# A change to a kernel

A Trainium2 kernel in raw Bass for eight cores. Each change is traced through the code before it is run; then its result is given, and at the end why.

## The inputs

From the reference program:

~~~python
kernel_name = 'mk_seq_postln_d1_jaxref_1024_1702a1'
def setup_inputs(seed: int = 0):
    np.random.seed(seed)
    _w = jnp.asarray
    def _L0_attn_setup():
        import jax, jax.numpy as jnp
        import numpy as np
        NUM_HEADS = 16
        key = jax.random.key(seed)
        ks = jax.random.split(key, 5)
        B, L, D = (2, 2048, 1024)
        x = jax.random.normal(ks[0], (B, L, D), dtype=jnp.float32)
        s = 1.0 / np.sqrt(D)
        Wqkv_w = jax.random.normal(ks[1], (3 * D, D), dtype=jnp.float32) * s
        Wqkv_b = jax.random.normal(ks[2], (3 * D,), dtype=jnp.float32) * 0.01
        out_w = jax.random.normal(ks[3], (D, D), dtype=jnp.float32) * s
        out_b = jax.random.normal(ks[4], (D,), dtype=jnp.float32) * 0.01
        return {'x': x, 'Wqkv_w': Wqkv_w, 'Wqkv_b': Wqkv_b, 'out_w': out_w, 'out_b': out_b}
    _L0_attn_in = _L0_attn_setup()
    def _L0_ffn_setup():
        import jax, jax.numpy as jnp
        import numpy as np
        DIM = 1024
        HIDDEN = 3072
        SCALE = 1.0 / 127.0
        def _dequant(w_int, dtype):
            return w_int.astype(dtype) * jnp.asarray(SCALE, dtype)
        key = jax.random.key(seed)
        k_x, k_g, k_u, k_d = jax.random.split(key, 4)
        x = jax.random.normal(k_x, (4, 2048, DIM), dtype=jnp.float32)
        w_gate = jax.random.randint(k_g, (HIDDEN, DIM), -127, 128, dtype=jnp.int32)
        w_up = jax.random.randint(k_u, (HIDDEN, DIM), -127, 128, dtype=jnp.int32)
        w_down = jax.random.randint(k_d, (DIM, HIDDEN), -127, 128, dtype=jnp.int32)
        return {'x': x, 'w_gate': w_gate, 'w_up': w_up, 'w_down': w_down}
    _L0_ffn_in = _L0_ffn_setup()
    _d = {
        "L0_attn_x": _L0_attn_in["x"],
        "L0_attn_Wqkv_w": _L0_attn_in["Wqkv_w"],
        "L0_attn_Wqkv_b": _L0_attn_in["Wqkv_b"],
        "L0_attn_out_w": _L0_attn_in["out_w"],
        "L0_attn_out_b": _L0_attn_in["out_b"],
        "L0_ffn_w_gate": _L0_ffn_in["w_gate"],
        "L0_ffn_w_up": _L0_ffn_in["w_up"],
        "L0_ffn_w_down": _L0_ffn_in["w_down"],
    }
    _x0 = _d["L0_attn_x"]
    _d["L0_attn_x"] = jax.random.normal(jax.random.fold_in(jax.random.key(seed), 1), (16, 2048, 1024), dtype=_x0.dtype)
    del _x0
    return _d
~~~

## The kernel

This version passes the check below.

~~~python
import contextlib
import numpy as np
import concourse.bass as bass
import concourse.mybir as mybir
from concourse.bass_utils import run_bass_kernel_spmd
F32 = mybir.dt.float32
BF16 = mybir.dt.bfloat16
I32 = mybir.dt.int32
AF = mybir.ActivationFunctionType
ALU = mybir.AluOpType
P = 128
D = 1024
DC = D // P
H3 = 3072
H3C = H3 // P
HEADS = 16
L = 2048
SEQS = 2
CHUNKS = SEQS * L // P
TILES = CHUNKS // 4
SCALE_K = 0.125
SQ = 1.0 / 127.0
EPS = 1e-5
SC, YO, ST, TR = 2, 4, 6, 7
SEMAPHORES = (
    "const", "cols", "bias", "wo", "xf0", "xf1", "xr0", "xr1", "tm0", "tm1", "fm0", "fm1",
    "wqk0", "wqk1", "wqk2", "wqk3", "wqk4", "wqk5", "wqk6", "wqk7", "wv0", "wv1",
    "cv2", "cv3", "cv4", "cv5", "cvd",
    "pair0", "pair1", "pair2", "pair3", "pair4", "pair5",
    "wd0", "wd1", "wd2", "wd3", "wd4", "wd5", "wd6",
    "lf0", "lf1", "lt0", "lt1", "lt2", "lt3", "out0", "out1", "out2",
    "proj", "kev", "qev", "vev", "kscale", "sc", "mask", "y", "yev", "S", "Sev", "kT", "ktev",
    "op", "xob", "res", "sq", "mean", "var", "sqrt", "rstd", "ln", "x1T", "x1ev",
    "g", "u", "silu", "h", "dn",
)
def at_slot(h):
    return 8 * (h // 8) + 4 * (h % 2) + (h % 8) // 2
def s_evacs(G):
    return G - G // 16
def gu_bank(f, hc):
    if f == 0 and hc < 12:
        return 0
    return 4 * (f % 2) + 2 * (hc % 2)
def dn_bank(f, cc):
    side = f % 2 if cc >= 2 else 1 - f % 2
    return 4 * side + 2 * (cc % 2)
WD_LOADS = [(0, 4), (4, 8), (8, 12), (12, 16), (16, 19), (19, 21), (21, 24)]
WD_OF = [i for i, (a, b) in enumerate(WD_LOADS) for _ in range(a, b)]
def build_core_program():
    nc = bass.Bass("TRN2", target_bir_lowering=False, dynamic_dma_scratch_size=8192)
    x_h = nc.dram_tensor("x", [SEQS * L, D], F32, kind="ExternalInput").ap()
    xT_h = nc.dram_tensor("xT", [TILES, P, DC, 512], F32, kind="ExternalInput").ap()
    wqk_h = nc.dram_tensor("wqk", [8, P, DC * 256], F32, kind="ExternalInput").ap()
    wv_h = nc.dram_tensor("wv", [2, P, DC * 512], F32, kind="ExternalInput").ap()
    cols_h = nc.dram_tensor("cols", [P, 16], F32, kind="ExternalInput").ap()
    vb_h = nc.dram_tensor("vb", [1, D], F32, kind="ExternalInput").ap()
    wo_h = nc.dram_tensor("wo", [P, DC * D], F32, kind="ExternalInput").ap()
    ob_h = nc.dram_tensor("ob", [1, D], F32, kind="ExternalInput").ap()
    wgu_h = nc.dram_tensor("wgu", [6, P, 8192], I32, kind="ExternalInput").ap()
    wd_h = nc.dram_tensor("wd", [P, H3C * D], I32, kind="ExternalInput").ap()
    out_h = nc.dram_tensor("out", [SEQS * L, D], F32, kind="ExternalOutput").ap()
    wgu_scr = nc.dram_tensor("wgu_scr", [4, P, 8192], BF16, kind="Internal").ap()
    wd_scr = nc.dram_tensor("wd_scr", [P, H3C * D], BF16, kind="Internal").ap()
    x1t_scr = nc.dram_tensor("x1t_scr", [CHUNKS, P, D], BF16, kind="Internal").ap()
    x1f_scr = nc.dram_tensor("x1f_scr", [CHUNKS, P, D], BF16, kind="Internal").ap()
    probe = nc.alloc_sbuf_tensor("_base_probe", [P, 4], F32)
    top = [nc.lookup_mloc(probe).addr]
    def put(name, shape, dtype, offset):
        return nc.alloc_sbuf_tensor_at(name, shape, dtype, offset=offset)
    def at(name, shape, dtype):
        o = (top[0] + 63) // 64 * 64
        n = 1
        for s in shape[1:]:
            n *= s
        top[0] = o + n * mybir.dt.size(dtype)
        return put(name, shape, dtype, o), o
    wqk, base = at("wqk_bf", [P, 8, DC, 256], BF16)
    wv, _ = at("wv_bf", [P, 2, DC, 512], BF16)
    pairs = [None, None]
    pairs += [put("wgu%d" % j, [P, 2, DC, 512], BF16, base + 16384 * (j - 2)) for j in (2, 3, 4)]
    pairs[0], _ = at("wgu0", [P, 2, DC, 512], BF16)
    pairs[1], _ = at("wgu1", [P, 2, DC, 512], BF16)
    wo, base = at("wo_bf", [P, DC, D], BF16)
    pairs.append(put("wgu5", [P, 2, DC, 512], BF16, base))
    qk0, h_base = at("qk0", [P, 16, 512], BF16)
    v0, _ = at("v0", [P, 4, D], BF16)
    h_fm = put("h_fm", [P, H3C, 512], BF16, h_base)
    v1, wd_base = at("v1", [P, 4, D], BF16)
    qk1, _ = at("qk1", [P, 16, 512], BF16)
    at_sb, _ = at("at_sb", [P, 2, HEADS, P], BF16)
    k_tm, _ = at("k_tm", [P, 2, D], BF16)
    y_fm, _ = at("y_fm", [P, DC, P], BF16)
    x1f, _ = at("x1f", [P, 2, D], BF16)
    S_sb, _ = at("S_sb", [P, 512], BF16)
    vb_bc, _ = at("vb_bc", [P, D], BF16)
    ob_bc, _ = at("ob_bc", [P, D], BF16)
    top[0] = wd_base + H3C * D * 2
    wd = put("wd_bf", [P, H3C, D], BF16, wd_base)
    qk, v = (qk0, qk1), (v0, v1)
    x_fm, base = at("x_fm", [P, 2, DC, 512], BF16)
    x1_fm = put("x1_fm", [P, 2, 4, DC, P], BF16, base)
    h1f, _ = at("h1f", [P, 3, D], F32)
    xr, base = at("xr", [P, 2, D], F32)
    x1_in = put("x1_in", [P, 4, D], BF16, base)
    x1_tm, _ = at("x1_tm", [P, 2, D], BF16)
    silu_s, _ = at("silu_s", [P, 2, 512], BF16)
    sqs, _ = at("sqs", [P, D], BF16)
    ident, _ = at("ident", [P, P], BF16)
    mask, _ = at("mask", [P, P], BF16)
    cols, _ = at("cols_sb", [P, 16], F32)
    ones, _ = at("ones", [1, P], BF16)
    zeros, _ = at("zeros", [1, 512], BF16)
    eps, _ = at("eps", [P, 1], F32)
    stats, _ = at("stats", [P, 3, 8], F32)
    assert top[0] <= 229376, top[0]
    ps = nc.alloc_psum_tensor("ps", [P, 8, 512], F32)
    tr = ps[:, TR, :].bitcast(BF16)
    mask8 = mask[:].unsqueeze(1).to_broadcast([P, 8, P])
    def two(b):
        return ps[:, b:b + 2, :].rearrange("p a n -> p (a n)")
    with contextlib.ExitStack() as ctx:
        sem = {n: ctx.enter_context(nc.semaphore(n)) for n in SEMAPHORES}
        block = ctx.enter_context(nc.Block())
        @block.tensor
        def _(e):
            def projection(T, idx):
                b = idx % 2
                if idx == 0:
                    e.wait_ge(sem["xf%d" % (T % 2)], 16 * (T // 2 + 1))
                if T > 0 and idx < 2:
                    e.wait_ge(sem["vev"], 8 * T - 1 + idx)
                if idx < 16:
                    i = idx // 2
                    oc = i if b else 8 + i
                    if idx >= 2:
                        e.wait_ge(sem["qev" if b else "kev"], 8 * T + i)
                    if T == 0 and i % 2 == 0:
                        e.wait_ge(sem["wqk%d" % (oc // 2)], 16)
                    for kc in range(DC):
                        ins = e.matmul(ps[:, b, :], wqk[:, oc // 2, kc, (oc % 2) * P:(oc % 2 + 1) * P],
                                       x_fm[:, T % 2, kc, :], start=(kc == 0), stop=(kc == DC - 1))
                else:
                    s, n2 = (idx - 16) // 2, idx % 2
                    if idx < 18:
                        e.wait_ge(sem["qev" if b else "kev"], 8 * T + 8)
                        if T == 0:
                            e.wait_ge(sem["wv%d" % n2], 16)
                    else:
                        e.wait_ge(sem["vev"], 8 * T + idx - 17)
                    for kc in range(DC):
                        ins = e.matmul(ps[:, b, :], x_fm[:, T % 2, kc, s * P:(s + 1) * P],
                                       wv[:, n2, kc, :], start=(kc == 0), stop=(kc == DC - 1))
                ins.then_inc(sem["proj"], 1)
            def gate(f, hc):
                n = 24 * f + hc
                b = gu_bank(f, hc)
                if hc == 0:
                    e.wait_ge(sem["lf%d" % (f % 2)], 16 * (f // 2 + 1))
                if f == 0 and hc % 4 == 0:
                    e.wait_ge(sem["pair%d" % (hc // 4)], 16)
                if f == 0 and hc == 0:
                    e.wait_ge(sem["vev"], 8 * TILES - 1)
                elif f == 0 and hc <= 12:
                    e.wait_ge(sem["silu"], hc)
                elif f == 0 and hc == 13:
                    e.wait_ge(sem["mask"], 2 * CHUNKS)
                elif hc < 2:
                    e.wait_ge(sem["res"], CHUNKS + 4 * (f - 1) + hc + 1)
                else:
                    e.wait_ge(sem["silu"], n - 1)
                for kc in range(DC):
                    ins = e.matmul(ps[:, b, :], pairs[hc // 4][:, 0, kc, (hc % 4) * P:(hc % 4 + 1) * P],
                                   x1_fm[:, f % 2, :, kc, :], start=(kc == 0), stop=(kc == DC - 1))
                ins.then_inc(sem["g"], 1)
            def up(f, hc):
                n = 24 * f + hc
                b = gu_bank(f, hc) + 1
                if f == 0 and hc == 0:
                    e.wait_ge(sem["vev"], 8 * TILES)
                elif f == 0 and hc <= 12:
                    e.wait_ge(sem["h"], hc)
                elif hc >= 2 and not (f == 0 and hc == 13):
                    e.wait_ge(sem["h"], n - 1)
                for kc in range(DC):
                    ins = e.matmul(ps[:, b, :], pairs[hc // 4][:, 1, kc, (hc % 4) * P:(hc % 4 + 1) * P],
                                   x1_fm[:, f % 2, :, kc, :], start=(kc == 0), stop=(kc == DC - 1))
                ins.then_inc(sem["u"], 1)
            def fill(G, k):
                T, idx = G // 4, 6 * (G % 4) + k
                if T < TILES - 1:
                    projection(T + 1, idx)
                elif idx % 2 == 0:
                    gate(0, idx // 2)
                else:
                    up(0, idx // 2)
            def scores(G, half):
                T, c = G // 4, G % 4
                if c == 0 and half == 0:
                    e.wait_ge(sem["kev"], 8 * T + 8)
                    e.wait_ge(sem["qev"], 8 * T + 8)
                if 2 * G + half > 0:
                    e.wait_ge(sem["mask"], 2 * G + half)
                for h in range(8 * half, 8 * half + 8):
                    r0, q = 64 * (h % 2), (h % 8) // 2
                    ins = e.matmul(ps[:, SC + h % 2, q * P:(q + 1) * P],
                                   qk[T % 2][r0:r0 + 64, 8 + h // 2, c * P:(c + 1) * P],
                                   qk[T % 2][r0:r0 + 64, h // 2, c * P:(c + 1) * P],
                                   start=(q == 0), stop=(q == 3), skip_group_check=True)
                ins.then_inc(sem["sc"], 1)
            def attend(G):
                T, c, g = G // 4, G % 4, G % 16
                e.wait_ge(sem["mask"], 2 * G + 2)
                e.wait_ge(sem["vev"], 8 * T + 2 * c + 2)
                if G > 0:
                    e.wait_ge(sem["res"], G)
                for h in range(HEADS):
                    r0, pair = 64 * (h % 2), h // 2
                    ins = e.matmul(ps[r0:r0 + 64, YO + pair // 4, (pair % 4) * P:(pair % 4 + 1) * P],
                                   v[T % 2][:, c, h * 64:(h + 1) * 64], at_sb[:, G % 2, at_slot(h), :],
                                   start=(pair % 4 == 0), stop=(g == 0), skip_group_check=True)
                if g > 0:
                    e.wait_ge(sem["Sev"], s_evacs(G))
                    for h in range(HEADS):
                        r0, pair = 64 * (h % 2), h // 2
                        ins = e.matmul(ps[r0:r0 + 64, YO + pair // 4, (pair % 4) * P:(pair % 4 + 1) * P],
                                       S_sb[r0:r0 + 64, pair * 64:(pair + 1) * 64],
                                       qk[T % 2][r0:r0 + 64, pair, c * P:(c + 1) * P],
                                       start=False, stop=True, skip_group_check=True)
                ins.then_inc(sem["y"], 1)
            def update_state(G):
                T, c, g = G // 4, G % 4, G % 16
                if g == 15:
                    return
                e.wait_ge(sem["ktev"], G + 1)
                if g == 0:
                    if G > 0:
                        e.wait_ge(sem["Sev"], s_evacs(G - 1))
                    e.matmul(ps[:, ST, :], ones[0:1, :], zeros[0:1, :], start=True, stop=True,
                             skip_group_check=True)
                for h in range(HEADS):
                    r0, pair = 64 * (h % 2), h // 2
                    ins = e.matmul(ps[r0:r0 + 64, ST, pair * 64:(pair + 1) * 64],
                                   k_tm[:, G % 2, h * 64:(h + 1) * 64], v[T % 2][:, c, h * 64:(h + 1) * 64],
                                   start=False, stop=(g == 14), skip_group_check=True)
                ins.then_inc(sem["S"], 1)
            def out_projection(G):
                e.wait_ge(sem["yev"], G + 1)
                if G == 0:
                    e.wait_ge(sem["wo"], 16)
                for n2 in range(2):
                    for kc in range(DC):
                        ins = e.matmul(ps[:, YO + n2, :], y_fm[:, kc, :], wo[:, kc, n2 * 512:(n2 + 1) * 512],
                                       start=(kc == 0), stop=(kc == DC - 1))
                ins.then_inc(sem["op"], 1)
            def k_transposes(G):
                T, c = G // 4, G % 4
                if c == 0:
                    e.wait_ge(sem["kev"], 8 * T + 8)
                if G > 2:
                    e.wait_ge(sem["x1ev"], G - 2)
                for fc in range(DC):
                    ins = e.transpose(tr[:, fc * P:(fc + 1) * P], qk[T % 2][:, 8 + fc, c * P:(c + 1) * P], ident[:])
                ins.then_inc(sem["kT"], 1)
            def x1_transposes(G):
                e.wait_ge(sem["ln"], G + 1)
                e.wait_ge(sem["ktev"], min(G + 3, CHUNKS))
                if G > 0:
                    e.wait_ge(sem["x1ev"], G)
                for fc in range(DC):
                    ins = e.transpose(tr[:, fc * P:(fc + 1) * P], x1_tm[:, G % 2, fc * P:(fc + 1) * P], ident[:])
                ins.then_inc(sem["x1T"], 1)
            def down(f, cc):
                b = dn_bank(f, cc)
                n = CHUNKS + 4 * f + cc
                if cc >= 2:
                    e.wait_ge(sem["h"], 24 * f + 21 + cc)
                elif f > 0:
                    e.wait_ge(sem["res"], n - 1)
                elif cc == 0:
                    e.wait_ge(sem["res"], CHUNKS)
                else:
                    e.wait_ge(sem["x1ev"], CHUNKS)
                    e.wait_ge(sem["Sev"], s_evacs(CHUNKS - 1))
                for hc in range(H3C):
                    if cc == 0:
                        e.wait_ge(sem["h"], 24 * f + hc + 1)
                        if f == 0:
                            e.wait_ge(sem["wd%d" % WD_OF[hc]], 16)
                    for n2 in range(2):
                        ins = e.matmul(ps[:, b + n2, :], h_fm[:, hc, cc * P:(cc + 1) * P],
                                       wd[:, hc, n2 * 512:(n2 + 1) * 512],
                                       start=(hc == 0), stop=(hc == H3C - 1))
                ins.then_inc(sem["dn"], 1)
            e.wait_ge(sem["const"], 7)
            for idx in range(24):
                projection(0, idx)
                if idx == 18:
                    scores(0, 0)
                if idx == 20:
                    scores(0, 1)
                if idx == 22:
                    k_transposes(0)
            for G in range(CHUNKS):
                more = G + 1 < CHUNKS
                if more:
                    scores(G + 1, 0)
                fill(G, 0)
                attend(G)
                update_state(G)
                fill(G, 1)
                if more:
                    scores(G + 1, 1)
                fill(G, 2)
                out_projection(G)
                if more:
                    k_transposes(G + 1)
                fill(G, 3)
                if G > 0:
                    x1_transposes(G - 1)
                fill(G, 4)
                fill(G, 5)
            for hc in range(12, H3C):
                gate(0, hc)
                up(0, hc)
                if hc == 13:
                    x1_transposes(CHUNKS - 1)
            for f in range(TILES):
                for hc in range(H3C if f else 0):
                    gate(f, hc)
                    up(f, hc)
                for cc in range(4):
                    down(f, cc)
        @block.vector
        def _(e):
            def q_evacuation(T, i):
                e.wait_ge(sem["proj"], 24 * T + 2 * i + 2)
                e.tensor_scalar(qk[T % 2][:, i, :], ps[:, 1, :], 1.0, cols[:, i:i + 1],
                                ALU.mult, ALU.add).then_inc(sem["qev"], 1)
            def v_evacuation(T, j):
                e.wait_ge(sem["proj"], 24 * T + 16 + j + 1)
                s, n2 = j // 2, j % 2
                e.tensor_tensor(v[T % 2][:, s, n2 * 512:(n2 + 1) * 512], ps[:, n2, :],
                                vb_bc[:, n2 * 512:(n2 + 1) * 512], ALU.add).then_inc(sem["vev"], 1)
            def hidden(f, hc):
                n = 24 * f + hc
                e.wait_ge(sem["silu"], n + 1)
                e.wait_ge(sem["u"], n + 1)
                e.tensor_tensor(h_fm[:, hc, :], silu_s[:, n % 2, :], ps[:, gu_bank(f, hc) + 1, :],
                                ALU.mult).then_inc(sem["h"], 1)
            def fill(G, k):
                T, idx = G // 4, 6 * (G % 4) + k
                if T == TILES - 1:
                    if idx % 2:
                        hidden(0, idx // 2)
                elif idx >= 16:
                    v_evacuation(T + 1, idx - 16)
                elif idx % 2:
                    q_evacuation(T + 1, idx // 2)
            def causal(G, half):
                e.wait_ge(sem["sc"], 2 * G + half + 1)
                e.tensor_tensor(at_sb[:, G % 2, 8 * half:8 * half + 8, :],
                                ps[:, SC:SC + 2, :].rearrange("p a (b q) -> p (a b) q", q=P),
                                mask8, ALU.mult).then_inc(sem["mask"], 1)
            def residual(G):
                e.wait_ge(sem["op"], G + 1)
                e.wait_ge(sem["xob"], G + 1)
                if G > 2:
                    e.wait_ge(sem["ln"], G - 2)
                e.scalar_tensor_tensor(h1f[:, G % 3, :], two(YO), 1.0, xr[:, G % 2, :], ALU.mult, ALU.add,
                                       accum_out=stats[:, G % 3, 0:1]).then_inc(sem["res"], 1)
            def residual2(f, cc):
                n = CHUNKS + 4 * f + cc
                q = 4 * f + cc
                e.wait_ge(sem["dn"], q + 1)
                e.wait_ge(sem["lt%d" % cc], 16 * (f + 1))
                if q > 2:
                    e.wait_ge(sem["out%d" % (n % 3)], 16 * (q // 3))
                else:
                    e.wait_ge(sem["ln"], n - 2)
                e.scalar_tensor_tensor(h1f[:, n % 3, :], two(dn_bank(f, cc)), SQ * SQ, x1_in[:, cc, :],
                                       ALU.mult, ALU.add,
                                       accum_out=stats[:, n % 3, 0:1]).then_inc(sem["res"], 1)
            def moments(n):
                st = stats[:, n % 3, :]
                e.wait_ge(sem["res"], n + 1)
                e.tensor_scalar_mul(st[:, 2:3], st[:, 0:1], -1.0 / (D * D)).then_inc(sem["mean"], 1)
                e.tensor_scalar_mul(st[:, 3:4], st[:, 0:1], -1.0 / D).then_inc(sem["mean"], 1)
                e.wait_ge(sem["mean"], 2 * n + 2)
                e.wait_ge(sem["sq"], n + 1)
                e.scalar_tensor_tensor(st[:, 4:5], st[:, 0:1], st[:, 2:3], st[:, 1:2],
                                       ALU.mult, ALU.add).then_inc(sem["var"], 1)
            def reciprocal(n):
                e.wait_ge(sem["sqrt"], n + 1)
                e.reciprocal(stats[:, n % 3, 6:7], stats[:, n % 3, 5:6]).then_inc(sem["rstd"], 1)
            def x1_evacuation(G):
                e.wait_ge(sem["x1T"], G + 1)
                if G > 1:
                    e.wait_ge(sem["fm%d" % (G % 2)], 16 * (G // 2))
                e.tensor_copy(x1f[:, G % 2, :], tr).then_inc(sem["x1ev"], 1)
            e.wait_ge(sem["cols"], 16)
            e.tensor_scalar_mul(cols[:, 8:16], cols[:, 8:16], SCALE_K).then_inc(sem["kscale"], 1)
            e.wait_ge(sem["bias"], 32)
            e.wait_ge(sem["const"], 7)
            for idx in range(24):
                if idx >= 16:
                    v_evacuation(0, idx - 16)
                elif idx % 2:
                    q_evacuation(0, idx // 2)
                if idx == 18:
                    causal(0, 0)
                if idx == 20:
                    causal(0, 1)
            for G in range(CHUNKS):
                more = G + 1 < CHUNKS
                if more:
                    causal(G + 1, 0)
                fill(G, 0)
                fill(G, 1)
                if more:
                    causal(G + 1, 1)
                fill(G, 2)
                residual(G)
                fill(G, 3)
                moments(G)
                if G > 0:
                    x1_evacuation(G - 1)
                reciprocal(G)
                fill(G, 4)
                fill(G, 5)
            for f in range(TILES):
                for hc in range(0 if f else 12, H3C):
                    hidden(f, hc)
                    if f == 0 and hc == 13:
                        x1_evacuation(CHUNKS - 1)
                    if f > 0 and hc == 1:
                        reciprocal(CHUNKS + 4 * f - 1)
                for cc in range(4):
                    residual2(f, cc)
                    moments(CHUNKS + 4 * f + cc)
                    if cc < 3 or f == TILES - 1:
                        reciprocal(CHUNKS + 4 * f + cc)
        @block.scalar
        def _(e):
            def k_evacuation(T, i):
                e.wait_ge(sem["proj"], 24 * T + 2 * i + 1)
                e.activation(qk[T % 2][:, 8 + i, :], ps[:, 0, :], AF.Identity, bias=cols[:, 8 + i:9 + i],
                             scale=SCALE_K).then_inc(sem["kev"], 1)
            def silu(f, hc):
                n = 24 * f + hc
                e.wait_ge(sem["g"], n + 1)
                if n > 1:
                    e.wait_ge(sem["h"], n - 1)
                e.activation(silu_s[:, n % 2, :], ps[:, gu_bank(f, hc), :], AF.Silu,
                             scale=SQ).then_inc(sem["silu"], 1)
            def fill(G, k):
                T, idx = G // 4, 6 * (G % 4) + k
                if idx % 2 == 0:
                    if T == TILES - 1:
                        silu(0, idx // 2)
                    elif idx < 16:
                        k_evacuation(T + 1, idx // 2)
            def square(n):
                e.wait_ge(sem["res"], n + 1)
                e.activation(sqs[:], h1f[:, n % 3, :], AF.Square, scale=1.0 / 32.0,
                             accum_out=stats[:, n % 3, 1:2]).then_inc(sem["sq"], 1)
            def root(n):
                e.wait_ge(sem["var"], n + 1)
                e.activation(stats[:, n % 3, 5:6], stats[:, n % 3, 4:5], AF.Sqrt,
                             bias=eps[:]).then_inc(sem["sqrt"], 1)
            def k_tokens(G):
                e.wait_ge(sem["kT"], G + 1)
                e.activation(k_tm[:, G % 2, :], tr, AF.Copy).then_inc(sem["ktev"], 1)
            e.wait_ge(sem["kscale"], 1)
            e.wait_ge(sem["const"], 7)
            for idx in range(0, 16, 2):
                k_evacuation(0, idx // 2)
            k_tokens(0)
            for G in range(CHUNKS):
                fill(G, 0)
                e.wait_ge(sem["y"], G + 1)
                e.activation(y_fm[:].rearrange("p a n -> p (a n)"), two(YO), AF.Copy).then_inc(sem["yev"], 1)
                if (G + 1) % 16 > 0:
                    e.wait_ge(sem["S"], s_evacs(G + 1))
                    e.activation(S_sb[:], ps[:, ST, :], AF.Copy).then_inc(sem["Sev"], 1)
                fill(G, 2)
                if G + 1 < CHUNKS:
                    k_tokens(G + 1)
                square(G)
                root(G)
                fill(G, 4)
            for f in range(TILES):
                for hc in range(0 if f else 12, H3C):
                    silu(f, hc)
                    if f > 0 and hc == 1:
                        root(CHUNKS + 4 * f - 1)
                for cc in range(4):
                    square(CHUNKS + 4 * f + cc)
                    if cc < 3 or f == TILES - 1:
                        root(CHUNKS + 4 * f + cc)
        @block.gpsimd
        def _(e):
            def load_x_fm(T):
                if T > 1:
                    e.wait_ge(sem["proj"], 24 * (T - 1))
                e.dma_start(out=x_fm[:, T % 2, :, :], in_=xT_h[T],
                            max_dma_last_dim=8192).then_inc(sem["xf%d" % (T % 2)], 16)
            def convert(k):
                if k < 16:
                    c = slice((k % 4) * 2048, (k % 4 + 1) * 2048)
                    e.dma_start(out=wgu_scr[k // 4][:, c], in_=wgu_h[2 + k // 4][:, c],
                                max_dma_last_dim=8192).then_inc(sem["cv%d" % (2 + k // 4)], 16)
                elif k < 28:
                    c = slice((k - 16) * 2048, (k - 15) * 2048)
                    e.dma_start(out=wd_scr[:, c], in_=wd_h[:, c],
                                max_dma_last_dim=8192).then_inc(sem["cvd"], 16)
            def add_bias(G):
                e.wait_ge(sem["xr%d" % (G % 2)], 16 * (G // 2 + 1))
                e.tensor_tensor(xr[:, G % 2, :], xr[:, G % 2, :], ob_bc[:], ALU.add).then_inc(sem["xob"], 1)
            def normalise(n, dest):
                st = stats[:, n % 3, :]
                e.wait_ge(sem["rstd"], n + 1)
                e.tensor_scalar(dest, h1f[:, n % 3, :], st[:, 3:4], st[:, 6:7],
                                ALU.add, ALU.mult).then_inc(sem["ln"], 1)
            load_x_fm(0)
            for i in range(4):
                e.dma_start(out=wqk[:, 4 + i, :, :], in_=wqk_h[4 + i],
                            max_dma_last_dim=8192).then_inc(sem["wqk%d" % (4 + i)], 16)
                e.dma_start(out=wqk[:, i, :, :], in_=wqk_h[i],
                            max_dma_last_dim=8192).then_inc(sem["wqk%d" % i], 16)
            e.dma_start(out=vb_bc[:], in_=vb_h.partition_broadcast(P)).then_inc(sem["bias"], 16)
            e.dma_start(out=ob_bc[:], in_=ob_h.partition_broadcast(P)).then_inc(sem["bias"], 16)
            for n2 in range(2):
                e.dma_start(out=wv[:, n2, :, :], in_=wv_h[n2],
                            max_dma_last_dim=8192).then_inc(sem["wv%d" % n2], 16)
            e.memset(ident[:], 0.0).then_inc(sem["const"], 1)
            e.wait_ge(sem["const"], 1)
            e.affine_select(out=ident[:], in_=ident[:], compare_op=ALU.not_equal, fill=1.0, base=0,
                            pattern=[[-1, P]], channel_multiplier=1).then_inc(sem["const"], 1)
            e.memset(mask[:], 1.0).then_inc(sem["const"], 1)
            e.wait_ge(sem["const"], 3)
            e.affine_select(out=mask[:], in_=mask[:], compare_op=ALU.is_ge, fill=0.0, base=0,
                            pattern=[[1, P]], channel_multiplier=-1).then_inc(sem["const"], 1)
            e.memset(ones[:], 1.0).then_inc(sem["const"], 1)
            e.memset(zeros[:], 0.0).then_inc(sem["const"], 1)
            e.memset(eps[:], EPS).then_inc(sem["const"], 1)
            e.dma_start(out=wo[:], in_=wo_h, max_dma_last_dim=8192).then_inc(sem["wo"], 16)
            load_x_fm(1)
            e.wait_ge(sem["bias"], 32)
            add_bias(0)
            for G in range(CHUNKS):
                T = G // 4
                if G + 1 < CHUNKS:
                    add_bias(G + 1)
                if G % 4 == 0 and T + 2 < TILES:
                    load_x_fm(T + 2)
                if G in (1, 2):
                    e.dma_start(out=pairs[G - 1][:].rearrange("p a b c -> p (a b c)"), in_=wgu_h[G - 1],
                                max_dma_last_dim=8192).then_inc(sem["pair%d" % (G - 1)], 16)
                if G >= 3:
                    convert(2 * (G - 3))
                    convert(2 * (G - 3) + 1)
                if G > 1:
                    e.wait_ge(sem["tm%d" % (G % 2)], 16 * (G // 2))
                    e.wait_ge(sem["x1T"], G - 1)
                normalise(G, x1_tm[:, G % 2, :])
            for n in range(CHUNKS, 2 * CHUNKS):
                normalise(n, h1f[:, n % 3, :])
        @block.sync
        def _(e):
            def load_xr(G):
                if G > 1:
                    e.wait_ge(sem["res"], G - 1)
                e.dma_start(out=xr[:, G % 2, :], in_=x_h[G * P:(G + 1) * P, :]).then_inc(sem["xr%d" % (G % 2)], 16)
            def store_x1(G):
                e.wait_ge(sem["ln"], G + 1)
                e.dma_start(out=x1t_scr[G], in_=x1_tm[:, G % 2, :]).then_inc(sem["tm%d" % (G % 2)], 16)
            def store_x1f(G):
                e.wait_ge(sem["x1ev"], G + 1)
                e.dma_start(out=x1f_scr[G], in_=x1f[:, G % 2, :]).then_inc(sem["fm%d" % (G % 2)], 16)
            def load_x1f(f):
                e.wait_ge(sem["fm0"], 16 * (2 * f + 2))
                e.wait_ge(sem["fm1"], 16 * (2 * f + 2))
                if f < 2:
                    e.wait_ge(sem["proj"], 24 * (TILES - 1 + f))
                else:
                    e.wait_ge(sem["u"], 24 * (f - 1))
                e.dma_start(out=x1_fm[:, f % 2, :, :, :].rearrange("p s k t -> p s (k t)"),
                            in_=x1f_scr[4 * f:4 * f + 4].rearrange("s p n -> p s n"),
                            ).then_inc(sem["lf%d" % (f % 2)], 16)
            def load_x1(f, cc):
                n = CHUNKS + 4 * f + cc
                e.wait_ge(sem["tm%d" % (cc % 2)], 16 * (2 * f + cc // 2 + 1))
                if f > 0:
                    e.wait_ge(sem["res"], n - 3)
                e.dma_start(out=x1_in[:, cc, :], in_=x1t_scr[4 * f + cc]).then_inc(sem["lt%d" % cc], 16)
            def load_pair(j):
                e.wait_ge(sem["cv%d" % j], 64)
                e.dma_start(out=pairs[j][:].rearrange("p a b c -> p (a b c)"),
                            in_=wgu_scr[j - 2]).then_inc(sem["pair%d" % j], 16)
            def load_wd(i):
                a, b = WD_LOADS[i]
                e.dma_start(out=wd[:, a:b, :].rearrange("p a n -> p (a n)"),
                            in_=wd_scr[:, a * D:b * D]).then_inc(sem["wd%d" % i], 16)
            def store_out(q):
                n = CHUNKS + q
                e.wait_ge(sem["ln"], n + 1)
                e.dma_start(out=out_h[q * P:(q + 1) * P, :], in_=h1f[:, n % 3, :]).then_inc(sem["out%d" % (n % 3)], 16)
            e.dma_start(out=cols[:], in_=cols_h).then_inc(sem["cols"], 16)
            load_xr(0)
            load_xr(1)
            for G in range(CHUNKS):
                if G == CHUNKS - 6:
                    load_x1f(0)
                if G == CHUNKS - 4:
                    e.wait_ge(sem["proj"], 24 * TILES)
                    load_pair(2)
                    load_pair(3)
                    load_pair(4)
                    load_x1f(1)
                if G + 2 < CHUNKS:
                    load_xr(G + 2)
                store_x1(G)
                if G > 0:
                    store_x1f(G - 1)
            e.wait_ge(sem["op"], CHUNKS)
            e.wait_ge(sem["xob"], CHUNKS)
            load_pair(5)
            e.wait_ge(sem["cvd"], 16 * 12)
            for i in (6, 0, 1, 2, 3, 4):
                load_wd(i)
            e.wait_ge(sem["res"], CHUNKS)
            for cc in range(4):
                load_x1(0, cc)
            store_x1f(CHUNKS - 1)
            e.wait_ge(sem["fm0"], 16 * CHUNKS // 2)
            e.wait_ge(sem["fm1"], 16 * CHUNKS // 2)
            load_wd(5)
            for f in range(TILES):
                if f > 0 and f + 1 < TILES:
                    load_x1f(f + 1)
                for cc in range(4):
                    if f + 1 < TILES:
                        load_x1(f + 1, cc)
                    store_out(4 * f + cc)
            e.wait_ge(sem["out0"], 16 * 11)
            e.wait_ge(sem["out1"], 16 * 10)
            e.wait_ge(sem["out2"], 16 * 11)
    return nc
_NC_CACHE = {}
def kernel(L0_attn_x, L0_attn_Wqkv_w, L0_attn_Wqkv_b, L0_attn_out_w,
           L0_attn_out_b, L0_ffn_w_gate, L0_ffn_w_up, L0_ffn_w_down):
    x = np.ascontiguousarray(np.asarray(L0_attn_x, dtype=np.float32))
    wqkv = np.asarray(L0_attn_Wqkv_w, np.float32)
    bias = np.asarray(L0_attn_Wqkv_b, np.float32)
    wqk = np.ascontiguousarray(wqkv[:2 * D].reshape(8, 256, DC, P).transpose(0, 3, 2, 1)).reshape(8, P, DC * 256)
    wv = np.ascontiguousarray(wqkv[2 * D:].reshape(2, 512, DC, P).transpose(0, 3, 2, 1)).reshape(2, P, DC * 512)
    cols = np.ascontiguousarray(bias[:2 * D].reshape(16, P).T)
    vb = np.ascontiguousarray(bias[2 * D:].reshape(1, D))
    wo = np.ascontiguousarray(np.asarray(L0_attn_out_w, np.float32).reshape(D, DC, P)
                              .transpose(2, 1, 0)).reshape(P, DC * D)
    ob = np.ascontiguousarray(np.asarray(L0_attn_out_b, np.float32).reshape(1, D))
    gu = np.stack([np.asarray(L0_ffn_w_gate, np.int32), np.asarray(L0_ffn_w_up, np.int32)])
    wgu = np.ascontiguousarray(gu.reshape(2, 6, 512, DC, P).transpose(1, 4, 0, 3, 2)).reshape(6, P, 8192)
    wd = np.ascontiguousarray(np.asarray(L0_ffn_w_down, np.int32).reshape(D, H3C, P)
                              .transpose(2, 1, 0)).reshape(P, H3C * D)
    if "nc" not in _NC_CACHE:
        _NC_CACHE["nc"] = build_core_program()
    nc = _NC_CACHE["nc"]
    in_maps = []
    for core in range(8):
        xc = x[2 * core:2 * core + 2].reshape(SEQS * L, D)
        xT = np.ascontiguousarray(xc.reshape(TILES, 512, DC, P).transpose(0, 3, 2, 1))
        in_maps.append({
            "x": np.ascontiguousarray(xc), "xT": xT, "wqk": wqk, "wv": wv, "cols": cols, "vb": vb,
            "wo": wo, "ob": ob, "wgu": wgu, "wd": wd,
        })
    res = run_bass_kernel_spmd(nc, in_maps, core_ids=list(range(8)))
    return np.concatenate([r["out"].reshape(SEQS, L, D) for r in res.results], axis=0)
~~~

## The check

Each version is built for the chip and then run in the instruction-level simulator with its race detector on. The run must end, and the outputs must be finite and agree with the reference within bounds. A version can fail by a data race, a semaphore race, a deadlock, NaN or inf, wrong values, a read of memory that it has not written, or a refusal by the build. The simulator fills memory that was never written with NaN and refuses most reads of bytes that still belong to an earlier tile. The race detector takes semaphore waits and drains, with what follows from them, as order. Queue order serves between TensorE's matmuls and transposes, except in the row-tile case below; on another engine it does not order a compute instruction's write after an earlier compute instruction's read, whatever the distance. It also counts as data races, when nothing orders them, two engines on one PSUM bank and 32-partition quadrant, reads included; two matmuls from different row tiles of one tiling mode into one bank and quadrant; and two Pool instructions in which different Q7 cores both read or both write the same 16 partitions, the cores being counted from each operand's start partition. A wait on an engine's compute instruction covers its earlier compute instructions. Most reads of SBUF or PSUM bytes last written under another tensor's name are refused, padding included.

## Change 1, to the kernel above

~~~diff
--- before.py
+++ after.py
@@ -23,13 +23,13 @@
 EPS = 1e-5
 SC, YO, ST, TR = 2, 4, 6, 7
 SEMAPHORES = (
-    "const", "cols", "bias", "wo", "xf0", "xf1", "xr0", "xr1", "tm0", "tm1", "fm0", "fm1",
+    "const", "cols", "bias", "wo", "xf0", "xf1", "xr0", "xr1", "kt0", "kt1", "tm0", "tm1", "fm0", "fm1",
     "wqk0", "wqk1", "wqk2", "wqk3", "wqk4", "wqk5", "wqk6", "wqk7", "wv0", "wv1",
     "cv2", "cv3", "cv4", "cv5", "cvd",
     "pair0", "pair1", "pair2", "pair3", "pair4", "pair5",
     "wd0", "wd1", "wd2", "wd3", "wd4", "wd5", "wd6",
     "lf0", "lf1", "lt0", "lt1", "lt2", "lt3", "out0", "out1", "out2",
-    "proj", "kev", "qev", "vev", "kscale", "sc", "mask", "y", "yev", "S", "Sev", "kT", "ktev",
+    "proj", "kev", "qev", "vev", "kscale", "sc", "mask", "y", "yev", "S", "Sev",
     "op", "xob", "res", "sq", "mean", "var", "sqrt", "rstd", "ln", "x1T", "x1ev",
     "g", "u", "silu", "h", "dn",
 )
@@ -82,11 +82,13 @@
     pairs[1], _ = at("wgu1", [P, 2, DC, 512], BF16)
     wo, base = at("wo_bf", [P, DC, D], BF16)
     pairs.append(put("wgu5", [P, 2, DC, 512], BF16, base))
-    qk0, h_base = at("qk0", [P, 16, 512], BF16)
+    q0, h_base = at("q0", [P, DC, 512], BF16)
+    k0, _ = at("k0", [P, 4, DC, P], BF16)
     v0, _ = at("v0", [P, 4, D], BF16)
     h_fm = put("h_fm", [P, H3C, 512], BF16, h_base)
     v1, wd_base = at("v1", [P, 4, D], BF16)
-    qk1, _ = at("qk1", [P, 16, 512], BF16)
+    q1, _ = at("q1", [P, DC, 512], BF16)
+    k1, _ = at("k1", [P, 4, DC, P], BF16)
     at_sb, _ = at("at_sb", [P, 2, HEADS, P], BF16)
     k_tm, _ = at("k_tm", [P, 2, D], BF16)
     y_fm, _ = at("y_fm", [P, DC, P], BF16)
@@ -96,7 +98,7 @@
     ob_bc, _ = at("ob_bc", [P, D], BF16)
     top[0] = wd_base + H3C * D * 2
     wd = put("wd_bf", [P, H3C, D], BF16, wd_base)
-    qk, v = (qk0, qk1), (v0, v1)
+    q_fm, k_fm, v = (q0, q1), (k0, k1), (v0, v1)
     x_fm, base = at("x_fm", [P, 2, DC, 512], BF16)
     x1_fm = put("x1_fm", [P, 2, 4, DC, P], BF16, base)
     h1f, _ = at("h1f", [P, 3, D], F32)
@@ -203,8 +205,8 @@
                 for h in range(8 * half, 8 * half + 8):
                     r0, q = 64 * (h % 2), (h % 8) // 2
                     ins = e.matmul(ps[:, SC + h % 2, q * P:(q + 1) * P],
-                                   qk[T % 2][r0:r0 + 64, 8 + h // 2, c * P:(c + 1) * P],
-                                   qk[T % 2][r0:r0 + 64, h // 2, c * P:(c + 1) * P],
+                                   k_fm[T % 2][r0:r0 + 64, c, h // 2, :],
+                                   q_fm[T % 2][r0:r0 + 64, h // 2, c * P:(c + 1) * P],
                                    start=(q == 0), stop=(q == 3), skip_group_check=True)
                 ins.then_inc(sem["sc"], 1)
             def attend(G):
@@ -224,14 +226,14 @@
                         r0, pair = 64 * (h % 2), h // 2
                         ins = e.matmul(ps[r0:r0 + 64, YO + pair // 4, (pair % 4) * P:(pair % 4 + 1) * P],
                                        S_sb[r0:r0 + 64, pair * 64:(pair + 1) * 64],
-                                       qk[T % 2][r0:r0 + 64, pair, c * P:(c + 1) * P],
+                                       q_fm[T % 2][r0:r0 + 64, pair, c * P:(c + 1) * P],
                                        start=False, stop=True, skip_group_check=True)
                 ins.then_inc(sem["y"], 1)
             def update_state(G):
                 T, c, g = G // 4, G % 4, G % 16
                 if g == 15:
                     return
-                e.wait_ge(sem["ktev"], G + 1)
+                e.wait_ge(sem["kt%d" % (G % 2)], 16 * (G // 2 + 1))
                 if g == 0:
                     if G > 0:
                         e.wait_ge(sem["Sev"], s_evacs(G - 1))
@@ -252,18 +254,8 @@
                         ins = e.matmul(ps[:, YO + n2, :], y_fm[:, kc, :], wo[:, kc, n2 * 512:(n2 + 1) * 512],
                                        start=(kc == 0), stop=(kc == DC - 1))
                 ins.then_inc(sem["op"], 1)
-            def k_transposes(G):
-                T, c = G // 4, G % 4
-                if c == 0:
-                    e.wait_ge(sem["kev"], 8 * T + 8)
-                if G > 2:
-                    e.wait_ge(sem["x1ev"], G - 2)
-                for fc in range(DC):
-                    ins = e.transpose(tr[:, fc * P:(fc + 1) * P], qk[T % 2][:, 8 + fc, c * P:(c + 1) * P], ident[:])
-                ins.then_inc(sem["kT"], 1)
             def x1_transposes(G):
                 e.wait_ge(sem["ln"], G + 1)
-                e.wait_ge(sem["ktev"], min(G + 3, CHUNKS))
                 if G > 0:
                     e.wait_ge(sem["x1ev"], G)
                 for fc in range(DC):
@@ -298,8 +290,6 @@
                     scores(0, 0)
                 if idx == 20:
                     scores(0, 1)
-                if idx == 22:
-                    k_transposes(0)
             for G in range(CHUNKS):
                 more = G + 1 < CHUNKS
                 if more:
@@ -312,8 +302,6 @@
                     scores(G + 1, 1)
                 fill(G, 2)
                 out_projection(G)
-                if more:
-                    k_transposes(G + 1)
                 fill(G, 3)
                 if G > 0:
                     x1_transposes(G - 1)
@@ -334,7 +322,7 @@
         def _(e):
             def q_evacuation(T, i):
                 e.wait_ge(sem["proj"], 24 * T + 2 * i + 2)
-                e.tensor_scalar(qk[T % 2][:, i, :], ps[:, 1, :], 1.0, cols[:, i:i + 1],
+                e.tensor_scalar(q_fm[T % 2][:, i, :], ps[:, 1, :], 1.0, cols[:, i:i + 1],
                                 ALU.mult, ALU.add).then_inc(sem["qev"], 1)
             def v_evacuation(T, j):
                 e.wait_ge(sem["proj"], 24 * T + 16 + j + 1)
@@ -443,8 +431,11 @@
         def _(e):
             def k_evacuation(T, i):
                 e.wait_ge(sem["proj"], 24 * T + 2 * i + 1)
-                e.activation(qk[T % 2][:, 8 + i, :], ps[:, 0, :], AF.Identity, bias=cols[:, 8 + i:9 + i],
-                             scale=SCALE_K).then_inc(sem["kev"], 1)
+                if T > 1 and i == 0:
+                    e.wait_ge(sem["kt0"], 16 * (2 * T - 2))
+                    e.wait_ge(sem["kt1"], 16 * (2 * T - 2))
+                e.activation(k_fm[T % 2][:, :, i, :], ps[:, 0, :].rearrange("p (c t) -> p c t", t=P), AF.Identity,
+                             bias=cols[:, 8 + i:9 + i], scale=SCALE_K).then_inc(sem["kev"], 1)
             def silu(f, hc):
                 n = 24 * f + hc
                 e.wait_ge(sem["g"], n + 1)
@@ -467,14 +458,10 @@
                 e.wait_ge(sem["var"], n + 1)
                 e.activation(stats[:, n % 3, 5:6], stats[:, n % 3, 4:5], AF.Sqrt,
                              bias=eps[:]).then_inc(sem["sqrt"], 1)
-            def k_tokens(G):
-                e.wait_ge(sem["kT"], G + 1)
-                e.activation(k_tm[:, G % 2, :], tr, AF.Copy).then_inc(sem["ktev"], 1)
             e.wait_ge(sem["kscale"], 1)
             e.wait_ge(sem["const"], 7)
             for idx in range(0, 16, 2):
                 k_evacuation(0, idx // 2)
-            k_tokens(0)
             for G in range(CHUNKS):
                 fill(G, 0)
                 e.wait_ge(sem["y"], G + 1)
@@ -483,8 +470,6 @@
                     e.wait_ge(sem["S"], s_evacs(G + 1))
                     e.activation(S_sb[:], ps[:, ST, :], AF.Copy).then_inc(sem["Sev"], 1)
                 fill(G, 2)
-                if G + 1 < CHUNKS:
-                    k_tokens(G + 1)
                 square(G)
                 root(G)
                 fill(G, 4)
@@ -577,6 +562,15 @@
             def store_x1f(G):
                 e.wait_ge(sem["x1ev"], G + 1)
                 e.dma_start(out=x1f_scr[G], in_=x1f[:, G % 2, :]).then_inc(sem["fm%d" % (G % 2)], 16)
+            def k_tokens(G):
+                T, c = G // 4, G % 4
+                if c == 0:
+                    e.wait_ge(sem["kev"], 8 * T + 8)
+                if G > 1:
+                    e.wait_ge(sem["S"], s_evacs(G - 1))
+                e.dma_start_transpose(k_tm[:, G % 2, :].rearrange("p (a n) -> p a n", n=P),
+                                      k_fm[T % 2][:, c, :, :].rearrange("p a n -> p (a n)"),
+                                      ).then_inc(sem["kt%d" % (G % 2)], 16)
             def load_x1f(f):
                 e.wait_ge(sem["fm0"], 16 * (2 * f + 2))
                 e.wait_ge(sem["fm1"], 16 * (2 * f + 2))
@@ -608,7 +602,10 @@
             e.dma_start(out=cols[:], in_=cols_h).then_inc(sem["cols"], 16)
             load_xr(0)
             load_xr(1)
+            k_tokens(0)
             for G in range(CHUNKS):
+                if G + 1 < CHUNKS:
+                    k_tokens(G + 1)
                 if G == CHUNKS - 6:
                     load_x1f(0)
                 if G == CHUNKS - 4:
~~~

### Trace

1. The diff in order.
 - Semaphores: "kt0" and "kt1" are added; "kT" and "ktev" are dropped.
 - SBUF: `qk0` becomes `q0` [P,8,512] and `k0` [P,4,8,128]; `qk1` becomes `q1` and `k1`.
 - PE `scores` and `attend` read `k_fm` and `q_fm`. `update_state` waits on kt.
 - PE `k_transposes` is removed with its two calls, and `x1_transposes` loses its ktev wait.
 - DVE `q_evacuation` writes `q_fm`.
 - ACT `k_evacuation` writes `k_fm[T % 2][:, :, i, :]` and waits kt0/kt1 for T > 1. ACT `k_tokens` is removed.
 - SP gains `k_tokens`, a transposing DMA from `k_fm` to `k_tm[:, G % 2]`, called once before the loop and at the top of each trip.

2. Space. `qk0` was 16*512*2 = 16384 bytes; `q0` and `k0` are 8192 each, so nothing grows. `h_fm` (24576 bytes) lies over q0, k0, v0. From `wd_base`: v1 0-8191, q1 8192-16383, k1 16384-24575, at_sb 24576-32767, k_tm 32768-36863. So `load_wd(2)` (hc 8-11) overwrites k1, and `load_wd(4)` (hc 16-18) overwrites k_tm and y_fm.

3. Layout. `k_evacuation(T, i)` writes [P, 4, 128] from a bank viewed "p (c t)", so `k_fm[p, c, i, t]` is feature 128i+p of token 128c+t. `scores` reads `k_fm[T % 2][r0:r0 + 64, c, h // 2, :]`: 64 features by 128 tokens, as before. All eight i are written before `kev` reaches 8T+8, which `scores` awaits at c == 0.

4. Is the transpose legal and does it give the right values? The source is [128, 1024] bf16 in SBUF and the destination [128, 8, 128] in SBUF. The Trainium skill's DMA page asks for a 2-byte dtype, a partition count that is a multiple of 16, an SBUF destination and issue from SP or ACT; all hold. With block a transposed, `k_tm[t, a, n] = k_fm[n, c, a, t]`, which is feature 128a+n of token t, the layout `update_state` slices at h*64. Only SP issues transposes, so there is one stream. Nothing here is illegal.

5. TR bank. With k transposes gone, PE writes it before `down(0, 1)` only in `x1_transposes(G)`, after `x1ev >= G`, and only DVE reads it. `down(0, 1)` in banks 6 and 7 still awaits `x1ev >= 32`. The removed ktev wait guarded an ACT reader that no longer exists. That part closes.

6. Can SP block the ring of waits? Trip G issues `k_tokens(G+1)`, needing `S >= s_evacs(G)`, that is `update_state(G-1)`. The preceding trip needed ln >= G and x1ev >= G-1, both from work before `update_state(G+1)`. `k_tokens(4)` in trip 3 needs kev 16, reached at G=2 (idx 14). At G=28 the wait proj 192 is met in fill of G=27. No cycle appears.

7. `k_evacuation` over old k. T=2, at G=4: kt0 >= 32 (G=0,2) and kt1 >= 32 (G=1,3), which covers T=0's four reads. Could G=5 supply part of kt1's 32? `k_tokens(5)` waits S >= 4, `update_state(3)`, which itself waited kt1 >= 32. Not in this trip. The argument relies on `update_state(G-2)` having waited for the DMA of G-2.

8. Does that hold at the sequence end? `update_state` begins `if g == 15: return`, before `e.wait_ge(sem["kt%d" % (G % 2)], ...)`. So no PE wait covers `k_tokens(15)` by itself. `k_tokens(15)` writes `k_tm[:, 1, :]`, as does `k_tokens(17)`. The latter's wait is `S >= s_evacs(16)` = 16 - 1 = 15. S reaches 15 with `update_state(14)`, which waited on kt0 only, for G=14. What orders the two writes?

9. Other paths to SP before `k_tokens(17)`, issued at the top of trip 16.
 - `store_x1(15)` awaits ln 16, hence rstd, sqrt and res of 15, back to `op` 16 and `attend(15)`. None of these reads k_tm or waits kt1 at 128.
 - ACT's `k_evacuation(5, 0)` does wait kt1 >= 16*8 = 128, but it is in `fill(16, 0)`, after `root(15)`, and nothing carries it back to SP by then.
 - `load_xr(17)` awaits res 16, which is the same chain.
 Both DMAs are on SP's queue, yet the Trainium skill's DMA page says two DMAs through the same engine are not ordered in their writes and that the completion semaphore is the ordering an author has. So the two writes to `k_tm[:, 1, :]` are unordered: a write-write data race.

10. The same gap touches the semaphore: with G=15 and G=17 both possibly in flight on kt1, `k_evacuation(5, 0)`'s wait for 128 can be met by a mix of their increments, the hazard that page warns of for two DMAs sharing one semaphore. The reader's wait in `update_state(17)`, 16*9 = 144, needs all nine DMAs, so its values are sound.

11. The end of the second sequence. `k_tokens(31)` reads `k1` chunk 3 and writes `k_tm[:, 1, :]`; `update_state(31)` returns early, and no wait asks kt1 for 256. SP later waits `op >= 32`, `xob`, cv5 and cvd, none of which follows from that DMA. `load_wd(2)` then writes k1 and `load_wd(4)` writes k_tm. Formerly `x1_transposes` waited ktev 32 and covered this. Now it is a second unordered pair, write after read and write after write.

12. `h_fm` over k0: `hidden(0, 8)` runs at G=30, after PE work following `update_state(27)`, which waited kt1 for G=27; kt0 for 26 was awaited earlier. This closes.

13. Weighing. The transpose's layout and legality hold, and finite results are likely since the older DMA finishes long before in practice. The ordering gap is in the code on every schedule: the first met is `k_tokens(17)` against `k_tokens(15)`, together with a possible semaphore race on kt1 at `k_evacuation(5, 0)`; then `load_wd(2)` and `load_wd(4)` against `k_tokens(31)`. The forecast is a data race, with some doubt over whether the checker reports the semaphore first or accepts order on one DMA queue.

Verdict before the run: it fails with a data race (chance of passing: 14 in 100).

### Result

The version failed with a data race.

~~~text
RaceCondition: Single-core race (core 0)
WRITE(wd_bf_66) without proper synchronization with prior op READ(k1_58) that updates kt1 to 256, but this WRITE only waited on kt1 >= 240. Both are SDMA packets (numbered per (queue, engine) ring, over the whole run, in the order their producers registered them): prior is packets on HWDGE queue of SP (qSPDynamicHW) engines 0,1,2,3,4,5,6,7,8,9,10,11,12,13,14,15 (#128 on engine 0); current is packets on HWDGE queue of SP (qSPDynamicHW) engines 0,1,2,3,4,5,6,7,8,9,10,11,12,13,14,15 (#137 on engine 0): the two DMAs spray these bytes over their engines differently (or the simulator does not know w [cut]
Prior Instruction I-13668 :  SP DmaTransposeAnt out=[dt.bfloat16@k_tm_60_set+1024:[[2048, 128], [128, 8], [1, 128]]] in=[dt.bfloat16@k1_58_set+3072:[[4096, 128], [1, 1024]]] tile_src_rows=16 tile_src_cols=128  update:S[kt1]+=16
Current Instruction I-13685 :  SP DMACopy out=[dt.bfloat16@wd_bf_66_set+8192:[[24576, 128], [1, 4096]]] in=[dt.bfloat16@wd_scr_set+8192:[[24576, 128], [1, 4096]]] queue=qSPDynamicHW mode=Copy oob_is_err=True cce_op=AluOpType.bypass single_packet=False ant_dge_precooked=True  update:S[wd2]+=16
~~~

## Trying a fix

Step 11 found this: `k_tokens(31)` reads k1 and raises kt1 to 256; `load_wd(2)` (wd2, offset 8192) follows only kt1 >= 240, from `update_state(29)`. The message is cut. SP must wait for 256; step 9's same slip, `k_tokens(17)` after `k_tokens(15)`, needs 128.

~~~diff
--- before.py
+++ after.py
@@ -569,4 +569,5 @@
                 if G > 1:
                     e.wait_ge(sem["S"], s_evacs(G - 1))
+                    e.wait_ge(sem["kt%d" % (G % 2)], 16 * (G // 2))
                 e.dma_start_transpose(k_tm[:, G % 2, :].rearrange("p (a n) -> p a n", n=P),
                                       k_fm[T % 2][:, c, :, :].rearrange("p a n -> p (a n)"),
@@ -624,4 +625,5 @@
             load_pair(5)
             e.wait_ge(sem["cvd"], 16 * 12)
+            e.wait_ge(sem["kt1"], 16 * CHUNKS // 2)
             for i in (6, 0, 1, 2, 3, 4):
                 load_wd(i)
~~~

kt1 gains sixteen times 16, so 256 is reachable and puts `k_tokens(31)` before every `load_wd`. Each later `k_tokens` now awaits the previous DMA on its slot, which was issued two trips earlier, so no cycle arises, and the count that `k_evacuation(5, 0)` awaits cannot be mixed. kt0 is covered through `update_state(30)` and `op`. What remains is the block layout of the transpose, whose values the first run never reached, and a hidden race after the weight loads. Chance of passing: 82 in 100.

The patched version passed the check.

The check passes with both waits in place; no run tested either alone, and the patched version was not run on a chip. The patch cures the fault. It is the wait for 256 that removes the reported race. The per-slot waits add no order that was missing, and the try is wrong that `k_tokens(17)` shows the same slip and "needs 128"; the hindsight gives the path that already ordered it. Tiles 6, 0 and 1 of `load_wd` now wait too. Moving `update_state`'s kt wait above `if g == 15: return` would also do. "issued two trips earlier" fails for `k_tokens(0)`, issued before the loop.

## Why change 1 failed

The deciding rule is in the Trainium skill's DMA page: within one queue of one DMA engine a later write follows an earlier read, but nothing orders DMAs across engines, and there a wait on a full completion count must. The message says that `k_tokens(31)` and `load_wd(2)` spread these bytes over their engines differently, or that the simulator does not know something of it (the message is cut there), and no wait that SP had passed followed from the completion of `k_tokens(31)`. Before the change PE read k1 in `k_transposes(31)`, issued before `out_projection(31)`, so `op` at 32 covered it.

So the hazard exists on a chip. The reported overlap alone spoils only an unread k_tm slot; a late k_tm write landing after `load_wd(4)` would corrupt down weights.

The trace in hindsight. The forecast was right. Step 11 decided it. Step 13 is false in "the first met is `k_tokens(17)` against `k_tokens(15)`": the message reports load 31 against `load_wd(2)`, which comes later. Step 9 is false in "So the two writes to `k_tm[:, 1, :]` are unordered", because it missed a path. SP issues `load_xr(16)` in trip 14, after `k_tokens(15)`. `add_bias(16)` on Pool waits for its full count, xr0 at 144, before `normalise(15)` raises ln to 16, and `store_x1(15)` waits for that before trip 16. Both DMAs cover 128 partitions and run on all 16 engines, and the DMA page says that an engine's semaphore increment lands only after every earlier write from that engine. So load 15 has landed when `k_tokens(17)` is issued. That this is why the checker was silent on the pair is likely, not shown by a run. No such later DMA is awaited between `k_tokens(31)` and `load_wd(2)`. By the same path step 10 is false in "with G=15 and G=17 both possibly in flight on kt1". Its conclusion that the values of `update_state(17)` are sound holds, but the wait for 144 alone would not show which load wrote last; the order of 15 before 17 does. In the patched version the wait for 256 closes step 11.

To carry over. When a compute copy is turned into a DMA, check for each issued DMA, especially those whose consumer returns early, that its completion is known before every later reuse of its source and destination bytes that nothing else orders: through a wait, on any engine that leads to the reuse, for its own full count, or for the full count of a later DMA on the same queue that uses all the same DMA engines.
